# Rebalancing the five-phase GNN pipeline: ELU, second-layer diagonal and softmax normalisation moved between engines, with new per-engine orders

A Trainium2 kernel in raw Bass, reviewed for correctness before it was run.

## The reference

~~~python
import numpy as np
import jax
import jax.numpy as jnp
def _softmax(x, axis=-1):
    return jax.nn.softmax(x, axis=axis)
def _gelu(x):
    return jax.nn.gelu(x, approximate=True)
def _silu(x):
    return jax.nn.silu(x)
def _sigmoid(x):
    return jax.nn.sigmoid(x)
def _layernorm(x, axis=-1, eps=1e-05):
    m = jnp.mean(x, axis=axis, keepdims=True)
    v = jnp.var(x, axis=axis, keepdims=True)
    return (x - m) / jnp.sqrt(v + eps)
def _scatter_add(tgt, idx, src, axis=0):
    return tgt.at[idx].add(src)
def _segment_sum(src, seg, n):
    return jax.ops.segment_sum(src, seg, n)
kernel_name = 'mk_adj_preln_d2_adj_r2_6da6c8'
def setup_inputs(seed: int=0):
    np.random.seed(seed)
    _w = jnp.asarray
    def _rec_inputs():
        import jax
        import jax.numpy as jnp
        _gk = jax.random.key(seed)
        x = -1.394e-06 + 0.9999 * jax.random.normal(jax.random.fold_in(_gk, 1), (64, 128, 256), jnp.float32)
        _a = jax.random.bernoulli(jax.random.fold_in(_gk, 2), 0.03125, (64, 128, 128))
        _a = jnp.logical_or(_a, jnp.swapaxes(_a, -1, -2))
        _a = jnp.logical_or(_a, jnp.eye(128, dtype=bool))
        adj = _a.astype(jnp.int32)
        return (x, adj)
    x, adj = _rec_inputs()
    def _L0_gnn_setup():
        import jax, jax.numpy as jnp
        import numpy as np
        NEG_INF = -1000000000.0
        NEG_SLOPE = 0.2
        def gat_layer(x, mask, W, a_src, a_dst, bias, concat):
            B, N, _ = x.shape
            H, F = a_src.shape
            xl = (x @ W).reshape(B, N, H, F)
            asrc = jnp.einsum('bnhf,hf->bnh', xl, a_src)
            adst = jnp.einsum('bnhf,hf->bnh', xl, a_dst)
            e = jax.nn.leaky_relu(asrc[:, :, None, :] + adst[:, None, :, :], NEG_SLOPE)
            e = jnp.where(mask[..., None], e, NEG_INF)
            attn = jax.nn.softmax(e, axis=1)
            out = jnp.einsum('bsdh,bshf->bdhf', attn, xl)
            if concat:
                out = out.reshape(B, N, H * F)
            else:
                out = out.mean(axis=2)
            return out + bias
        key = jax.random.key(seed)
        ks = jax.random.split(key, 10)
        B, N, Din, Fh, H, Dout = (8, 512, 256, 128, 4, 256)
        s = 0.05
        return {'adj': jax.random.randint(ks[0], (B, N, N), 0, 2, dtype=jnp.int32), 'x': jax.random.normal(ks[1], (B, N, Din), dtype=jnp.float32), 'W1': jax.random.normal(ks[2], (Din, H * Fh), dtype=jnp.float32) * s, 'att_src1': jax.random.normal(ks[3], (H, Fh), dtype=jnp.float32) * s, 'att_dst1': jax.random.normal(ks[4], (H, Fh), dtype=jnp.float32) * s, 'b1': jax.random.normal(ks[5], (H * Fh,), dtype=jnp.float32) * s, 'W2': jax.random.normal(ks[6], (H * Fh, Dout), dtype=jnp.float32) * s, 'att_src2': jax.random.normal(ks[7], (1, Dout), dtype=jnp.float32) * s, 'att_dst2': jax.random.normal(ks[8], (1, Dout), dtype=jnp.float32) * s, 'b2': jax.random.normal(ks[9], (Dout,), dtype=jnp.float32) * s}
    _L0_gnn_all = _L0_gnn_setup()
    _L0_gnn_in = {k: v for k, v in _L0_gnn_all.items() if k in ('W1', 'att_src1', 'att_dst1', 'b1', 'W2', 'att_src2', 'att_dst2', 'b2')}
    del _L0_gnn_all
    def _L1_gnn_setup():
        import jax, jax.numpy as jnp
        import numpy as np
        B, N, D = (8, 512, 256)
        NH = 8
        DK = D // NH
        key = jax.random.key(seed)
        ks = jax.random.split(key, 6)
        x = jax.random.normal(ks[0], (B, N, D), dtype=jnp.float32)
        adj = jax.random.randint(ks[1], (B, N, N), 0, 2, dtype=jnp.int32)
        adj = jnp.maximum(adj, jnp.eye(N, dtype=jnp.int32)[None])
        s = 1.0 / np.sqrt(D)
        Wq = jax.random.normal(ks[2], (D, D), dtype=jnp.float32) * s
        Wk = jax.random.normal(ks[3], (D, D), dtype=jnp.float32) * s
        Wv = jax.random.normal(ks[4], (D, D), dtype=jnp.float32) * s
        Wo = jax.random.normal(ks[5], (D, D), dtype=jnp.float32) * s
        return {'x': x, 'adj': adj, 'Wq': Wq, 'Wk': Wk, 'Wv': Wv, 'Wo': Wo}
    _L1_gnn_all = _L1_gnn_setup()
    _L1_gnn_in = {k: v for k, v in _L1_gnn_all.items() if k in ('Wq', 'Wk', 'Wv', 'Wo')}
    del _L1_gnn_all
    return {'x': x, 'adj': adj, 'L0_gnn_W1': _L0_gnn_in['W1'], 'L0_gnn_att_src1': _L0_gnn_in['att_src1'], 'L0_gnn_att_dst1': _L0_gnn_in['att_dst1'], 'L0_gnn_b1': _L0_gnn_in['b1'], 'L0_gnn_W2': _L0_gnn_in['W2'], 'L0_gnn_att_src2': _L0_gnn_in['att_src2'], 'L0_gnn_att_dst2': _L0_gnn_in['att_dst2'], 'L0_gnn_b2': _L0_gnn_in['b2'], 'L1_gnn_Wq': _L1_gnn_in['Wq'], 'L1_gnn_Wk': _L1_gnn_in['Wk'], 'L1_gnn_Wv': _L1_gnn_in['Wv'], 'L1_gnn_Wo': _L1_gnn_in['Wo']}
def reference(x, adj, L0_gnn_W1, L0_gnn_att_src1, L0_gnn_att_dst1, L0_gnn_b1, L0_gnn_W2, L0_gnn_att_src2, L0_gnn_att_dst2, L0_gnn_b2, L1_gnn_Wq, L1_gnn_Wk, L1_gnn_Wv, L1_gnn_Wo):
    import jax
    import jax.numpy as jnp
    def _L0_gnn_ref(adj, x, W1, att_src1, att_dst1, b1, W2, att_src2, att_dst2, b2):
        import jax, jax.numpy as jnp
        import numpy as np
        NEG_INF = -1000000000.0
        NEG_SLOPE = 0.2
        def gat_layer(x, mask, W, a_src, a_dst, bias, concat):
            B, N, _ = x.shape
            H, F = a_src.shape
            xl = (x @ W).reshape(B, N, H, F)
            asrc = jnp.einsum('bnhf,hf->bnh', xl, a_src)
            adst = jnp.einsum('bnhf,hf->bnh', xl, a_dst)
            e = jax.nn.leaky_relu(asrc[:, :, None, :] + adst[:, None, :, :], NEG_SLOPE)
            e = jnp.where(mask[..., None], e, NEG_INF)
            attn = jax.nn.softmax(e, axis=1)
            out = jnp.einsum('bsdh,bshf->bdhf', attn, xl)
            if concat:
                out = out.reshape(B, N, H * F)
            else:
                out = out.mean(axis=2)
            return out + bias
        B, N, _ = adj.shape
        mask = (adj > 0) | jnp.eye(N, dtype=bool)[None]
        h = jax.nn.elu(gat_layer(x, mask, W1, att_src1, att_dst1, b1, concat=True))
        h = gat_layer(h, mask, W2, att_src2, att_dst2, b2, concat=False)
        return h
    def _L1_gnn_ref(x, adj, Wq, Wk, Wv, Wo):
        import jax, jax.numpy as jnp
        import numpy as np
        B, N, D = (8, 512, 256)
        NH = 8
        DK = D // NH
        b, n, d = x.shape
        sqrt_dk = jnp.asarray(np.sqrt(DK), dtype=x.dtype)
        def heads(t):
            return t.reshape(b, n, NH, DK).transpose(0, 2, 1, 3)
        q = heads(x @ Wq)
        k = heads(x @ Wk)
        v = heads(x @ Wv)
        scores = jnp.einsum('bhnd,bhmd->bhnm', q, k) / sqrt_dk
        mask = adj.astype(bool)[:, None]
        scores = jnp.where(mask, scores, -jnp.inf)
        attn = jax.nn.softmax(scores, axis=-1)
        out = jnp.einsum('bhnm,bhmd->bhnd', attn, v)
        out = out.transpose(0, 2, 1, 3).reshape(b, n, d)
        return jax.nn.relu(out) @ Wo
    h = jnp.maximum(_layernorm(x, axis=-1), 0.0)
    x = x + _L0_gnn_ref(adj, h, L0_gnn_W1, L0_gnn_att_src1, L0_gnn_att_dst1, L0_gnn_b1, L0_gnn_W2, L0_gnn_att_src2, L0_gnn_att_dst2, L0_gnn_b2)
    h = jnp.maximum(_layernorm(x, axis=-1), 0.0)
    x = x + _L1_gnn_ref(h, adj, L1_gnn_Wq, L1_gnn_Wk, L1_gnn_Wv, L1_gnn_Wo)
    return x
_drawn_inputs = setup_inputs
def setup_inputs(seed=0):
    import zlib
    import numpy as np
    out = dict(_drawn_inputs(seed))
    spreads = {}
    factors = {'L0_gnn_att_src1': 4.036,
     'L0_gnn_att_dst1': 8.0,
     'L0_gnn_att_src2': 8.0,
     'L0_gnn_att_dst2': 30.139}
    for name, (base, spread) in spreads.items():
        noise = np.random.default_rng([zlib.crc32(name.encode()), seed]).standard_normal(out[name].shape)
        drawn = base * np.exp(spread * noise) if base else spread * noise
        out[name] = jnp.asarray(drawn.astype(out[name].dtype))
    for name, factor in factors.items():
        out[name] = (out[name] * factor).astype(out[name].dtype)
    return out
~~~

## The kernel before

This version passed the check below.

~~~python
from contextlib import ExitStack
import concourse.bass as bass
from concourse import mybir
F32 = mybir.dt.float32
BF16 = mybir.dt.bfloat16
I32 = mybir.dt.int32
ALU = mybir.AluOpType
ACT = mybir.ActivationFunctionType
AX = mybir.AxisListType
EPS = 1e-5
SLOPE = 0.2
BIG = 1e30
UNROLL = 4
P_, A_, B_, C_, D_ = range(5)
class Graph:
    def __init__(self, base, unrolled, lag, count):
        self.n = base + (unrolled - lag)
        self.four = (unrolled - lag) % 4
        self.two = (unrolled - lag) % 2
        self.dma = base * 4 + 16 * ((unrolled - lag) // 4 + 1)
        self.active = not isinstance(base, int) or 0 <= self.n < count
def wait(eng, sem, value):
    if not isinstance(value, int) or value > 0:
        eng.wait_ge(sem, value)
def done(eng, sem, g):
    wait(eng, sem, g.n + 1)
def free(eng, sem, g, ring=2):
    wait(eng, sem, g.n + 1 - ring)
def gnn_kernel(nc, x, adj, W1, att_src1, att_dst1, b1, W2, att_src2, att_dst2, b2, Wq, Wk, Wv, Wo, out):
    G, N, D = x.shape
    H, F = att_src1.shape
    HF = H * F
    KD = D // 128
    NH, DK = 8, D // 8
    HALF = HF // 2 + 2 * (H // 2)
    SCALE = float(DK) ** -0.5
    ctx = ExitStack()
    with ctx:
        def sb(name, shape, dt=F32):
            return ctx.enter_context(nc.sbuf_tensor(name, shape, dt))
        def sem(name):
            return ctx.enter_context(nc.semaphore(name))
        ident = sb("ident", [128, 128])
        ident_bf = sb("ident_bf", [128, 128], BF16)
        offdiag = sb("offdiag", [128, 128])
        ones = sb("ones", [128, 128])
        minus_half = sb("minus_half", [128, 1])
        pause = sb("pause", [128, 1])
        w1 = sb("w1", [128, KD, 2, HALF])
        w2 = sb("w2", [128, H, D + 2])
        wqk = sb("wqk", [128, KD, 2, D])
        wv = sb("wv", [128, KD, D])
        wo = sb("wo", [128, KD, D])
        b1_all = sb("b1_all", [128, HF])
        b2_all = sb("b2_all", [128, D])
        att1 = sb("att1", [128, 2, HF])
        att2 = sb("att2", [128, 2, D])
        prod = sb("prod", [128, 4, HF])
        x_in = sb("x_in", [128, 4, D])
        adj_in = sb("adj_in", [128, 4, N], I32)
        mask_gat = sb("mask_gat", [128, 4, N], BF16)
        mask_mha = sb("mask_mha", [128, 4, N], BF16)
        stats = sb("stats", [128, 2, 2, 6])
        mv = sb("mv", [128, 2, 2, 2])
        var = sb("var", [128, 2, 2])
        rstd = sb("rstd", [128, 2, 2])
        z = sb("z", [128, 2, 2, D])
        hT = sb("hT", [128, 2, D])
        xl = sb("xl", [128, 2, HF])
        ab = sb("ab", [128, 2, 2, 4])
        diag = sb("diag", [128, 2, HF])
        zb = sb("zb", [128, 2, HF])
        lr = sb("lr", [128, 2, HF])
        mx = sb("mx", [128, 2, H])
        nmx = sb("nmx", [128, 2, H])
        eT = sb("eT", [128, 2, HF])
        sm = sb("sm", [128, 2, H])
        rs = sb("rs", [128, 2, H])
        eTn = sb("eTn", [128, 2, HF])
        en = sb("en", [128, 2, HF])
        ex = sb("ex", [128, 2, HF])
        ex1 = sb("ex1", [128, 2, HF])
        h1T = sb("h1T", [128, 2, HF])
        xl2 = sb("xl2", [128, 2, D])
        ab2 = sb("ab2", [128, 2, 2])
        diag2 = sb("diag2", [128, 2, N])
        zb2 = sb("zb2", [128, 2, N])
        lr2 = sb("lr2", [128, 2, N])
        mx2 = sb("mx2", [128, 2, 1])
        nmx2 = sb("nmx2", [128, 2, 1])
        eT2 = sb("eT2", [128, 2, N])
        sm2 = sb("sm2", [128, 2, 1])
        rs2 = sb("rs2", [128, 2, 1])
        en2 = sb("en2", [128, 2, N])
        x1 = sb("x1", [128, 4, D])
        h2T = sb("h2T", [128, 2, D])
        qkT = sb("qkT", [128, 2, 4, N])
        vv = sb("vv", [128, 2, NH, DK + 1])
        mx3 = sb("mx3", [128, 2, NH])
        nmx3 = sb("nmx3", [128, 2, NH])
        e3 = sb("e3", [128, 2, NH, N])
        e3T = sb("e3T", [128, 2, NH, N])
        rs3 = sb("rs3", [128, 2, NH])
        att = sb("att", [128, 2, D])
        attT = sb("attT", [128, 2, D])
        x_out = sb("x_out", [128, 4, D])
        bank = ctx.enter_context(nc.psum_tensor("bank", [128, 8, 512], F32))
        XL, EM, X2, AV, Z2, Z = bank[:, 0:2, :], bank[:, 2:4, :], bank[:, 4], bank[:, 5], bank[:, 6], bank[:, 7]
        QK, ET2, T3, V, O2, S = bank[:, 0], bank[:, 4], bank[:, 5], bank[:, 1], bank[:, 6], bank[:, 2:4, :]
        T2, ET, WO, T1, O1 = bank[:, 4], bank[:, 7], bank[:, 5], bank[:, 0], bank[:, 6]
        names = """ident_set ones_set const_set weights_in att_in w1_prod w1_set w2_prod w2_set
            masks_set stats_set mv_set var_set rstd_set z_set
            stats2_set mv2_set var2_set rstd2_set z2_set
            t1_done hT_set xl_done xl_set ab_set diag_set zsc_done zb_set lr_set mx_set nmx_set eT_set rs_set eTn_set
            et_done en_set o1_done ex_set ex1_set h1T_set x2_done xl2_set ab2_set diag2_set zsc2_done zb2_set lr2_set
            mx2_set nmx2_set eT2_set rs2_set et2_done en2_set o2_done x1_set t2_done h2T_set qk_done qkT_set v_done
            vv_set s_half s_done mx3_set nmx3_set e3_set em_done e3T_set av_done rs3_set att_set t3_done attT_set wo_done
            x_out_set""".split()
        s = {n: sem(n) for n in names}
        x_here = [sem(f"x_here{i}") for i in range(4)]
        adj_here = [sem(f"adj_here{i}") for i in range(4)]
        stored = [sem(f"stored{i}") for i in range(4)]
        def head_at(j):
            return j // 4 + (0, 4, 2, 6)[j % 4]
        def steps(eng, body):
            last = G + D_
            for t in range(2 * UNROLL):
                body([Graph(t - t % UNROLL, t % UNROLL, lag, G) for lag in range(5)])
            with eng.Fori(2 * UNROLL, G - UNROLL + 1, UNROLL) as t:
                for u in range(UNROLL):
                    body([Graph(t, u, lag, G) for lag in range(5)])
            for t in range(G, last):
                body([Graph(t - t % UNROLL, t % UNROLL, lag, G) for lag in range(5)])
        def run(body_functions, graphs):
            for function, phase in body_functions:
                if graphs[phase].active:
                    function(graphs[phase])
        block = ctx.enter_context(nc.Block())
        @block.sync
        def _(sp):
            for k in range(KD):
                sp.dma_start(w1[:, k, :, 0:HF // 2], W1[k * 128:(k + 1) * 128, :].rearrange("p (a c) -> p a c", a=2)).then_inc(s["weights_in"], 16)
            for k in range(2):
                sp.dma_start(att1[:, k, :], (att_src1, att_dst1)[k].rearrange("h f -> (h f)").partition_broadcast(128)).then_inc(s["att_in"], 16)
                sp.dma_start(att2[:, k, :], (att_src2, att_dst2)[k].rearrange("h f -> (h f)").partition_broadcast(128)).then_inc(s["att_in"], 16)
            sp.dma_start(b1_all[:, :], b1.partition_broadcast(128)).then_inc(s["weights_in"], 16)
            sp.dma_start(b2_all[:, :], b2.partition_broadcast(128)).then_inc(s["weights_in"], 16)
            sp.dma_start(w2[:, :, 0:D], W2.rearrange("(k p) n -> p k n", p=128)).then_inc(s["weights_in"], 16)
            sp.dma_start(wqk[:, :, 0, :], Wq.rearrange("(k p) n -> p k n", p=128)).then_inc(s["weights_in"], 16)
            sp.dma_start(wqk[:, :, 1, :], Wk.rearrange("(k p) n -> p k n", p=128)).then_inc(s["weights_in"], 16)
            sp.dma_start(wv[:, :, :], Wv.rearrange("(k p) n -> p k n", p=128)).then_inc(s["weights_in"], 16)
            sp.dma_start(wo[:, :, :], Wo.rearrange("(k p) n -> p k n", p=128)).then_inc(s["weights_in"], 16)
            def load(g):
                free(sp, s["x1_set"], g, 4)
                sp.dma_start(x_in[:, g.four, :], x[bass.ds(g.n, 1)].rearrange("a n d -> (a n) d")).then_inc(x_here[g.four], 16)
                free(sp, s["masks_set"], g, 4)
                sp.dma_start(adj_in[:, g.four, :], adj[bass.ds(g.n, 1)].rearrange("a n d -> (a n) d")).then_inc(adj_here[g.four], 16)
            def store(g):
                done(sp, s["x_out_set"], g)
                sp.dma_start(out[bass.ds(g.n, 1)].rearrange("a n d -> (a n) d"), x_out[:, g.four, :]).then_inc(stored[g.four], 16)
            steps(sp, lambda graphs: run([(load, P_), (store, D_)], graphs))
            for n in range(4):
                sp.wait_ge(stored[n], 16 * (G // 4))
        @block.gpsimd
        def _(pool):
            pool.memset(ident[:, :], 0.0).then_inc(s["ident_set"], 1)
            pool.memset(offdiag[:, :], -BIG).then_inc(s["ident_set"], 1)
            pool.memset(ones[:, :], 1.0).then_inc(s["ones_set"], 1)
            pool.memset(minus_half[:, :], -0.5).then_inc(s["ones_set"], 1)
            pool.memset(vv[:, :, :, DK:DK + 1], 1.0).then_inc(s["ones_set"], 1)
            pool.wait_ge(s["ident_set"], 2)
            for tile, fill in ((ident, 1.0), (offdiag, 0.0)):
                pool.affine_select(out=tile[:, :], in_=tile[:, :], compare_op=ALU.not_equal, fill=fill, base=0,
                                   pattern=[[-1, 128]], channel_multiplier=1).then_inc(s["ident_set"], 1)
            pool.wait_ge(s["ident_set"], 4)
            pool.tensor_copy(ident_bf[:, :], ident[:, :]).then_inc(s["ident_set"], 1)
            def diagonals(g):
                done(pool, s["ab_set"], g)
                free(pool, s["zsc_done"], g)
                pool.tensor_tensor(
                    diag[:, g.two, :].rearrange("p (a h n) -> p a h n", a=2, h=2),
                    ident[:, :].unsqueeze(1).unsqueeze(1).to_broadcast((128, 2, 2, N)),
                    ab[:, g.two, :, 0:2].unsqueeze(3).to_broadcast((128, 2, 2, N)), ALU.mult).then_inc(s["diag_set"], 1)
            def rsqrt(g, which, var_set, free_sem, rstd_set):
                done(pool, s[var_set], g)
                free(pool, s[free_sem], g)
                pool.tensor_tensor(rstd[:, g.two, which:which + 1], var[:, g.two, which:which + 1], minus_half[:, :], ALU.pow).then_inc(s[rstd_set], 1)
            def rsqrt1(g):
                rsqrt(g, 0, "var_set", "z_set", "rstd_set")
            def rsqrt2(g):
                rsqrt(g, 1, "var2_set", "z2_set", "rstd2_set")
            steps(pool, lambda graphs: run([(rsqrt1, P_), (diagonals, A_), (rsqrt2, B_)], graphs))
        @block.scalar
        def _(act):
            def relu1(g):
                done(act, s["t1_done"], g)
                free(act, s["xl_done"], g)
                act.activation(hT[:, g.two, :], T1[:, 0:D], ACT.Relu).then_inc(s["hT_set"], 1)
            def gat1_exp(g):
                done(act, s["nmx_set"], g)
                free(act, s["eTn_set"], g)
                for h in range(H):
                    ins = act.activation(eT[:, g.two, h * N:(h + 1) * N], lr[:, g.two, h * N:(h + 1) * N], ACT.Exp,
                                         bias=nmx[:, g.two, h:h + 1], accum_out=sm[:, g.two, h:h + 1])
                ins.then_inc(s["eT_set"], 1)
            def gat1_copy(g):
                done(act, s["et_done"], g)
                free(act, s["o1_done"], g)
                act.activation(en[:, g.two, :], ET[:, :], ACT.Copy).then_inc(s["en_set"], 1)
            def elu_exp(g):
                done(act, s["o1_done"], g)
                free(act, s["ex1_set"], g)
                act.activation(ex[:, g.two, :], O1[:, :], ACT.Exp).then_inc(s["ex_set"], 1)
            def gat2_exp(g):
                done(act, s["nmx2_set"], g)
                free(act, s["et2_done"], g)
                free(act, s["rs2_set"], g)
                act.activation(eT2[:, g.two, :], lr2[:, g.two, :], ACT.Exp, bias=nmx2[:, g.two, :],
                               accum_out=sm2[:, g.two, :]).then_inc(s["eT2_set"], 1)
            def gat2_copy(g):
                done(act, s["et2_done"], g)
                free(act, s["o2_done"], g)
                act.activation(en2[:, g.two, :], ET2[:, 0:N], ACT.Copy).then_inc(s["en2_set"], 1)
            def relu2(g):
                done(act, s["t2_done"], g)
                free(act, s["v_done"], g)
                act.activation(h2T[:, g.two, :], T2[:, 0:D], ACT.Relu).then_inc(s["h2T_set"], 1)
            def qk_copy(g):
                done(act, s["qk_done"], g)
                free(act, s["s_done"], g)
                act.activation(qkT[:, g.two, :, :], QK.rearrange("p (c n) -> p c n", c=4), ACT.Copy).then_inc(s["qkT_set"], 1)
            def mha_exp(g):
                done(act, s["nmx3_set"], g)
                free(act, s["em_done"], g)
                for h in range(NH):
                    ins = act.activation(e3[:, g.two, h, :], S[:, h // 4, (h % 4) * N:(h % 4 + 1) * N], ACT.Exp,
                                         bias=nmx3[:, g.two, h:h + 1], scale=SCALE)
                ins.then_inc(s["e3_set"], 1)
            def mha_copy(g):
                done(act, s["em_done"], g)
                free(act, s["av_done"], g)
                act.activation(e3T[:, g.two, :, :], EM.rearrange("p b (h n) -> p (b h) n", h=4), ACT.Copy).then_inc(s["e3T_set"], 1)
            def att_copy(g):
                done(act, s["t3_done"], g)
                free(act, s["wo_done"], g)
                act.activation(attT[:, g.two, :], T3[:, 0:D], ACT.Copy).then_inc(s["attT_set"], 1)
            steps(act, lambda graphs: run([
                (elu_exp, B_), (mha_copy, D_), (gat2_exp, B_), (qk_copy, C_), (gat2_copy, B_),
                (att_copy, D_), (gat1_exp, A_), (relu2, B_), (gat1_copy, A_), (relu1, P_), (mha_exp, C_),
            ], graphs))
        @block.vector
        def _(dve):
            dve.wait_ge(s["weights_in"], 16 * 9)
            dve.wait_ge(s["att_in"], 16 * 4)
            for k in range(KD):
                for j in range(2):
                    dve.tensor_tensor(prod[:, 2 * k + j, :].rearrange("p (a c) -> p a c", a=2), w1[:, k, :, 0:HF // 2],
                                      att1[:, j, :].rearrange("p (a c) -> p a c", a=2), ALU.mult).then_inc(s["w1_prod"], 1)
            dve.wait_ge(s["w1_prod"], 2 * KD)
            for k in range(KD):
                for j in range(2):
                    dve.tensor_reduce(w1[:, k, :, HF // 2 + 2 * j:HF // 2 + 2 * j + 2],
                                      prod[:, 2 * k + j, :].rearrange("p (a h f) -> p a h f", a=2, h=2), AX.X, ALU.add).then_inc(s["w1_set"], 1)
            dve.wait_ge(s["w1_set"], 2 * KD)
            for j in range(2):
                for half in range(2):
                    dve.tensor_tensor(prod[:, 2 * j + half, :].rearrange("p (a c) -> p a c", a=2), w2[:, 2 * half:2 * half + 2, 0:D],
                                      att2[:, j, :].unsqueeze(1).to_broadcast((128, 2, D)), ALU.mult).then_inc(s["w2_prod"], 1)
            dve.wait_ge(s["w2_prod"], 4)
            for j in range(2):
                dve.tensor_reduce(w2[:, :, D + j:D + j + 1], prod[:, 2 * j:2 * j + 2, :].rearrange("p b (a c) -> p b a c", a=2),
                                  AX.X, ALU.add).then_inc(s["w2_set"], 1)
            def moments(g, which, src, stats_set, mv_set, var_set):
                dve.bn_stats(stats[:, g.two, which, :], src).then_inc(s[stats_set], 1)
                done(dve, s[stats_set], g)
                dve.memset(pause[:, :], 0.0)
                dve.bn_aggr(mv[:, g.two, which, :], stats[:, g.two, which, :]).then_inc(s[mv_set], 1)
                done(dve, s[mv_set], g)
                dve.tensor_scalar(var[:, g.two, which:which + 1], mv[:, g.two, which, 1:2], EPS, None, ALU.add).then_inc(s[var_set], 1)
            def normed(g, which, src, rstd_set, free_sem, z_set):
                done(dve, s[rstd_set], g)
                free(dve, s[free_sem], g)
                dve.tensor_scalar(z[:, g.two, which, :], src, mv[:, g.two, which, 0:1], rstd[:, g.two, which:which + 1],
                                  ALU.subtract, ALU.mult).then_inc(s[z_set], 1)
            def masks(g):
                dve.wait_ge(adj_here[g.four], g.dma)
                free(dve, s["s_done"], g, 4)
                dve.tensor_scalar(mask_mha[:, g.four, :], adj_in[:, g.four, :], 0.0, -BIG, ALU.is_equal, ALU.mult)
                dve.scalar_tensor_tensor(out=mask_gat[:, g.four, :], in0=adj_in[:, g.four, :], scalar=0.0, in1=offdiag[:, :],
                                         op0=ALU.is_le, op1=ALU.mult).then_inc(s["masks_set"], 1)
            def norm1_moments(g):
                dve.wait_ge(x_here[g.four], g.dma)
                moments(g, 0, x_in[:, g.four, :], "stats_set", "mv_set", "var_set")
            def norm1_apply(g):
                normed(g, 0, x_in[:, g.four, :], "rstd_set", "t1_done", "z_set")
            def elu(g):
                done(dve, s["ex_set"], g)
                dve.tensor_scalar(ex1[:, g.two, :], ex[:, g.two, :], 1.0, 1.0, ALU.min, ALU.subtract).then_inc(s["ex1_set"], 1)
                done(dve, s["ex1_set"], g)
                free(dve, s["x2_done"], g)
                dve.tensor_tensor(h1T[:, g.two, :], O1[:, :], ex1[:, g.two, :], ALU.max).then_inc(s["h1T_set"], 1)
            def xl_evac(g):
                done(dve, s["xl_done"], g)
                free(dve, s["diag_set"], g)
                dve.tensor_copy(ab[:, g.two, :, :], XL[:, :, HF // 2:HALF]).then_inc(s["ab_set"], 1)
                free(dve, s["o1_done"], g)
                dve.tensor_tensor(xl[:, g.two, :].rearrange("p (a c) -> p a c", a=2), XL[:, :, 0:HF // 2],
                                  b1_all[:, :].rearrange("p (a c) -> p a c", a=2), ALU.add).then_inc(s["xl_set"], 1)
            def xl2_evac(g):
                done(dve, s["x2_done"], g)
                dve.tensor_copy(ab2[:, g.two, :], X2[:, D:D + 2]).then_inc(s["ab2_set"], 1)
                free(dve, s["o2_done"], g)
                dve.tensor_tensor(xl2[:, g.two, :], X2[:, 0:D], b2_all[:, :], ALU.add).then_inc(s["xl2_set"], 1)
                done(dve, s["ab2_set"], g)
                free(dve, s["zsc2_done"], g)
                dve.tensor_scalar(diag2[:, g.two, :], ident[:, :], ab2[:, g.two, 0:1], None, ALU.mult).then_inc(s["diag2_set"], 1)
            def att_norm(g):
                done(dve, s["av_done"], g)
                av = AV[:, 0:NH * (DK + 1)].rearrange("p (h c) -> p h c", h=NH)
                dve.reciprocal(rs3[:, g.two, :].unsqueeze(2), av[:, :, DK:DK + 1]).then_inc(s["rs3_set"], 1)
                done(dve, s["rs3_set"], g)
                free(dve, s["t3_done"], g)
                dve.scalar_tensor_tensor(out=att[:, g.two, :].rearrange("p (h c) -> p h c", h=NH), in0=av[:, :, 0:DK], scalar=0.0,
                                         in1=rs3[:, g.two, :].unsqueeze(2).to_broadcast((128, NH, DK)),
                                         op0=ALU.max, op1=ALU.mult).then_inc(s["att_set"], 1)
            def gat2_scores(g):
                done(dve, s["zsc2_done"], g)
                dve.tensor_scalar(zb2[:, g.two, :], Z2[:, 0:N], ab2[:, g.two, 1:2], None, ALU.add).then_inc(s["zb2_set"], 1)
                done(dve, s["zb2_set"], g)
                free(dve, s["eT2_set"], g)
                dve.scalar_tensor_tensor(out=lr2[:, g.two, :], in0=zb2[:, g.two, :], scalar=SLOPE, in1=zb2[:, g.two, :],
                                         op0=ALU.mult, op1=ALU.max).then_inc(s["lr2_set"], 1)
                done(dve, s["lr2_set"], g)
                dve.tensor_reduce(mx2[:, g.two, :], lr2[:, g.two, :], AX.X, ALU.max).then_inc(s["mx2_set"], 1)
                done(dve, s["mx2_set"], g)
                dve.tensor_scalar(nmx2[:, g.two, :], mx2[:, g.two, :], -1.0, None, ALU.mult).then_inc(s["nmx2_set"], 1)
            def gat1_scores(g):
                done(dve, s["zsc_done"], g)
                dve.tensor_tensor(zb[:, g.two, :].rearrange("p (a h n) -> p a h n", a=2, h=2),
                                  Z.rearrange("p (a h n) -> p a h n", a=2, h=2),
                                  ab[:, g.two, :, 2:4].unsqueeze(3).to_broadcast((128, 2, 2, N)), ALU.add).then_inc(s["zb_set"], 1)
                done(dve, s["zb_set"], g)
                free(dve, s["eT_set"], g)
                dve.scalar_tensor_tensor(out=lr[:, g.two, :], in0=zb[:, g.two, :], scalar=SLOPE, in1=zb[:, g.two, :],
                                         op0=ALU.mult, op1=ALU.max).then_inc(s["lr_set"], 1)
                done(dve, s["lr_set"], g)
                dve.tensor_reduce(mx[:, g.two, :], lr[:, g.two, :].rearrange("p (h n) -> p h n", h=H), AX.X, ALU.max).then_inc(s["mx_set"], 1)
                done(dve, s["mx_set"], g)
                dve.tensor_scalar(nmx[:, g.two, :], mx[:, g.two, :], -1.0, None, ALU.mult).then_inc(s["nmx_set"], 1)
            def gat2_recip(g):
                done(dve, s["eT2_set"], g)
                dve.reciprocal(rs2[:, g.two, :], sm2[:, g.two, :]).then_inc(s["rs2_set"], 1)
            def v_evac(g):
                done(dve, s["v_done"], g)
                free(dve, s["av_done"], g)
                dve.tensor_copy(vv[:, g.two, :, 0:DK], V[:, 0:D].rearrange("p (h c) -> p h c", h=NH)).then_inc(s["vv_set"], 1)
            def residual1(g):
                done(dve, s["o2_done"], g)
                done(dve, s["rs2_set"], g)
                dve.scalar_tensor_tensor(out=x1[:, g.four, :], in0=O2[:, 0:D], scalar=rs2[:, g.two, :], in1=x_in[:, g.four, :],
                                         op0=ALU.mult, op1=ALU.add).then_inc(s["x1_set"], 1)
            def norm2_moments(g):
                done(dve, s["x1_set"], g)
                moments(g, 1, x1[:, g.four, :], "stats2_set", "mv2_set", "var2_set")
            def norm2_apply(g):
                normed(g, 1, x1[:, g.four, :], "rstd2_set", "t2_done", "z2_set")
            def gat1_normalise(g):
                done(dve, s["eT_set"], g)
                dve.reciprocal(rs[:, g.two, :], sm[:, g.two, :]).then_inc(s["rs_set"], 1)
                done(dve, s["rs_set"], g)
                free(dve, s["et_done"], g)
                for h in range(H):
                    ins = dve.tensor_scalar(eTn[:, g.two, h * N:(h + 1) * N], eT[:, g.two, h * N:(h + 1) * N], rs[:, g.two, h:h + 1], None, ALU.mult)
                ins.then_inc(s["eTn_set"], 1)
            def mha_max(g):
                done(dve, s["s_done"], g)
                dve.tensor_reduce(mx3[:, g.two, :], S.rearrange("p b (h n) -> p (b h) n", h=4), AX.X, ALU.max).then_inc(s["mx3_set"], 1)
                done(dve, s["mx3_set"], g)
                free(dve, s["e3_set"], g)
                dve.tensor_scalar(nmx3[:, g.two, :], mx3[:, g.two, :], -SCALE, None, ALU.mult).then_inc(s["nmx3_set"], 1)
            def residual2(g):
                done(dve, s["wo_done"], g)
                if not isinstance(g.n, int) or g.n >= 4:
                    dve.wait_ge(stored[g.four], g.dma - 16)
                dve.tensor_tensor(x_out[:, g.four, :], WO[:, 0:D], x1[:, g.four, :], ALU.add).then_inc(s["x_out_set"], 1)
            dve.wait_ge(s["ident_set"], 5)
            steps(dve, lambda graphs: run([
                (elu, B_), (norm1_moments, P_), (masks, P_), (xl_evac, A_), (xl2_evac, B_), (norm1_apply, P_), (att_norm, D_), (gat2_scores, B_),
                (gat1_scores, A_), (gat2_recip, B_), (v_evac, C_), (residual1, B_), (norm2_moments, B_), (gat1_normalise, A_),
                (norm2_apply, B_), (mha_max, C_), (residual2, D_),
            ], graphs))
        @block.tensor
        def _(pe):
            pe.wait_ge(s["weights_in"], 16 * 9)
            pe.wait_ge(s["ident_set"], 5)
            pe.wait_ge(s["ones_set"], 3)
            pe.wait_ge(s["w1_set"], 2 * KD)
            pe.wait_ge(s["w2_set"], 2)
            def chunks(tile, g):
                return tile[:, g.two, :].rearrange("p (k n) -> p k n", n=128)
            def project1(g):
                done(pe, s["hT_set"], g)
                free(pe, s["vv_set"], g, 3)
                for a in range(2):
                    for k in range(KD):
                        ins = pe.matmul(XL[:, a, 0:HALF], chunks(hT, g)[:, k], w1[:, k, a, :], start=k == 0, stop=k == KD - 1)
                ins.then_inc(s["xl_done"], 1)
            def mha_transpose(g):
                done(pe, s["e3_set"], g)
                for h in range(NH):
                    ins = pe.transpose(EM[:, h // 4, (h % 4) * N:(h % 4 + 1) * N], e3[:, g.two, h, :], ident[:, :])
                ins.then_inc(s["em_done"], 1)
            def project2(g):
                done(pe, s["h1T_set"], g)
                free(pe, s["h2T_set"], g, 1)
                for k in range(H):
                    ins = pe.matmul(X2[:, 0:D + 2], h1T[:, g.two, k * F:(k + 1) * F], w2[:, k, :], start=k == 0, stop=k == H - 1)
                ins.then_inc(s["x2_done"], 1)
            def mha_av(g):
                done(pe, s["e3T_set"], g)
                done(pe, s["vv_set"], g)
                free(pe, s["x_out_set"], g, 1)
                for j in range(NH):
                    h = head_at(j)
                    ins = pe.matmul(AV[:, h * (DK + 1):(h + 1) * (DK + 1)], e3T[:, g.two, j, :], vv[:, g.two, h, :], start=True, stop=True)
                ins.then_inc(s["av_done"], 1)
            def scores2(g):
                done(pe, s["diag2_set"], g)
                done(pe, s["h1T_set"], g)
                pe.matmul(Z2[:, 0:N], ones[:, :], diag2[:, g.two, :], start=True, stop=False)
                pe.matmul(Z2[:, 0:N], mask_gat[:, g.four, :], ident_bf[:, :], start=False, stop=True).then_inc(s["zsc2_done"], 1)
            def scores1(g):
                done(pe, s["diag_set"], g)
                done(pe, s["masks_set"], g)
                free(pe, s["en_set"], g, 1)
                pe.matmul(Z[:, :], ones[:, :], diag[:, g.two, :], start=True, stop=False)
                pe.matmul(Z[:, :], mask_gat[:, g.four, :], ident_bf[:, :].unsqueeze(1).to_broadcast((128, H, N)),
                          start=False, stop=True).then_inc(s["zsc_done"], 1)
            def qk(g):
                done(pe, s["h2T_set"], g)
                wait(pe, s["xl_set"], min(g.n + 3, G) if isinstance(g.n, int) else g.n + 3)
                for c in range(4):
                    for k in range(KD):
                        ins = pe.matmul(QK[:, c * N:(c + 1) * N], wqk[:, k, c // 2, (c % 2) * 128:(c % 2 + 1) * 128], chunks(h2T, g)[:, k],
                                        start=k == 0, stop=k == KD - 1)
                ins.then_inc(s["qk_done"], 1)
            def transpose2(g):
                done(pe, s["eT2_set"], g)
                done(pe, s["xl2_set"], g)
                pe.transpose(ET2[:, 0:N], eT2[:, g.two, :], ident[:, :]).then_inc(s["et2_done"], 1)
            def att_transpose(g):
                done(pe, s["att_set"], g)
                for k in range(KD):
                    ins = pe.transpose(T3[:, k * N:(k + 1) * N], att[:, g.two, k * 128:(k + 1) * 128], ident[:, :])
                ins.then_inc(s["t3_done"], 1)
            def project_v(g):
                for k in range(KD):
                    ins = pe.matmul(V[:, 0:D], chunks(h2T, g)[:, k], wv[:, k, :], start=k == 0, stop=k == KD - 1)
                ins.then_inc(s["v_done"], 1)
            def aggregate2(g):
                done(pe, s["en2_set"], g)
                pe.matmul(O2[:, 0:D], en2[:, g.two, :], xl2[:, g.two, :], start=True, stop=True).then_inc(s["o2_done"], 1)
            def scores3(g, columns):
                for col in columns:
                    for b in range(2):
                        pe.matmul(S[:, b, col * N:(col + 1) * N], ident_bf[:, :], mask_mha[:, g.four, :], start=True, stop=False)
                    for b in range(2):
                        h = head_at(4 * b + col)
                        r = slice(DK * (h % 4), DK * (h % 4 + 1))
                        ins = pe.matmul(S[:, b, col * N:(col + 1) * N], qkT[r, g.two, h // 4, :], qkT[r, g.two, 2 + h // 4, :], start=False, stop=True)
                return ins
            def scores3_first(g):
                done(pe, s["qkT_set"], g)
                wait(pe, s["e3T_set"], g.n)
                scores3(g, (0, 1)).then_inc(s["s_half"], 1)
            def scores3_last(g):
                done(pe, s["s_half"], g)
                scores3(g, (2, 3)).then_inc(s["s_done"], 1)
            def norm2_transpose(g):
                done(pe, s["z2_set"], g)
                done(pe, s["en2_set"], g)
                for k in range(KD):
                    ins = pe.transpose(T2[:, k * N:(k + 1) * N], z[:, g.two, 1, k * 128:(k + 1) * 128], ident[:, :])
                ins.then_inc(s["t2_done"], 1)
            def transpose1(g):
                done(pe, s["eTn_set"], g)
                for h in range(H):
                    ins = pe.transpose(ET[:, h * N:(h + 1) * N], eTn[:, g.two, h * N:(h + 1) * N], ident[:, :])
                ins.then_inc(s["et_done"], 1)
            def project_out(g):
                done(pe, s["attT_set"], g)
                for k in range(KD):
                    ins = pe.matmul(WO[:, 0:D], chunks(attT, g)[:, k], wo[:, k, :], start=k == 0, stop=k == KD - 1)
                ins.then_inc(s["wo_done"], 1)
            def norm1_transpose(g):
                done(pe, s["z_set"], g)
                wait(pe, s["qkT_set"], g.n - 2)
                for k in range(KD):
                    ins = pe.transpose(T1[:, k * N:(k + 1) * N], z[:, g.two, 0, k * 128:(k + 1) * 128], ident[:, :])
                ins.then_inc(s["t1_done"], 1)
            def aggregate1(g):
                done(pe, s["en_set"], g)
                done(pe, s["xl_set"], g)
                wait(pe, s["x1_set"], g.n)
                for h in range(H):
                    ins = pe.matmul(O1[:, h * N:(h + 1) * N], xl[:, g.two, h * F:(h + 1) * F], en[:, g.two, h * N:(h + 1) * N], start=True, stop=True)
                ins.then_inc(s["o1_done"], 1)
            steps(pe, lambda graphs: run([
                (project1, A_), (mha_transpose, D_), (project2, B_), (mha_av, D_), (scores2, B_), (scores1, A_), (qk, C_),
                (transpose2, B_), (att_transpose, D_), (scores3_first, C_), (project_v, C_), (aggregate2, B_), (scores3_last, C_), (norm2_transpose, B_),
                (transpose1, A_), (project_out, D_), (norm1_transpose, P_), (aggregate1, A_),
            ], graphs))
_INS = ['x', 'adj', 'L0_gnn_W1', 'L0_gnn_att_src1', 'L0_gnn_att_dst1', 'L0_gnn_b1', 'L0_gnn_W2', 'L0_gnn_att_src2',
        'L0_gnn_att_dst2', 'L0_gnn_b2', 'L1_gnn_Wq', 'L1_gnn_Wk', 'L1_gnn_Wv', 'L1_gnn_Wo']
def kernel(**inputs):
    import numpy as _np
    import concourse.bacc as _bacc
    from concourse import mybir as _mybir
    from concourse.bass_utils import run_bass_kernel_spmd as _run
    nc = _bacc.Bacc("TRN2", target_bir_lowering=False, num_devices=1)
    arrays, args = {}, []
    for name in _INS:
        a = _np.ascontiguousarray(inputs[name])
        arrays[f"in_{name}_dram"] = a
        args.append(nc.dram_tensor(f"in_{name}_dram", a.shape, _mybir.dt.from_np(a.dtype), kind="ExternalInput").ap())
    shape = _np.shape(inputs["x"])
    args.append(nc.dram_tensor("out_dram", shape, _mybir.dt.float32, kind="ExternalOutput").ap())
    gnn_kernel(nc, *args)
    r = _run(nc, [arrays], core_ids=[0])
    return r.results[0]["out_dram"]
~~~

## The change

The change takes elementwise work off the vector engine. The scalar engine now computes `relu(1 - exp(x))` for the ELU, and the vector engine finishes it with one `max`. GpSimd builds `diag2` and multiplies `eT` by the reciprocal sums. The per-trip orders on the scalar, vector, GpSimd and tensor engines are rearranged to match, and `relu2` moves into phase C so that the scalar engine no longer waits at the end of phase B.

~~~diff
--- before.py
+++ after.py
@@ -180,17 +180,27 @@
                 pool.tensor_tensor(
                     diag[:, g.two, :].rearrange("p (a h n) -> p a h n", a=2, h=2),
                     ident[:, :].unsqueeze(1).unsqueeze(1).to_broadcast((128, 2, 2, N)),
                     ab[:, g.two, :, 0:2].unsqueeze(3).to_broadcast((128, 2, 2, N)), ALU.mult).then_inc(s["diag_set"], 1)
+            def diagonal2(g):
+                done(pool, s["ab2_set"], g)
+                free(pool, s["zsc2_done"], g)
+                pool.tensor_tensor(diag2[:, g.two, :], ident[:, :], ab2[:, g.two, 0:1].to_broadcast((128, N)), ALU.mult).then_inc(s["diag2_set"], 1)
+            def normalise(g):
+                done(pool, s["rs_set"], g)
+                done(pool, s["eT_set"], g)
+                free(pool, s["et_done"], g)
+                pool.tensor_tensor(eTn[:, g.two, :].rearrange("p (h n) -> p h n", h=H), eT[:, g.two, :].rearrange("p (h n) -> p h n", h=H),
+                                   rs[:, g.two, :].unsqueeze(2).to_broadcast((128, H, N)), ALU.mult).then_inc(s["eTn_set"], 1)
             def rsqrt(g, which, var_set, free_sem, rstd_set):
                 done(pool, s[var_set], g)
                 free(pool, s[free_sem], g)
                 pool.tensor_tensor(rstd[:, g.two, which:which + 1], var[:, g.two, which:which + 1], minus_half[:, :], ALU.pow).then_inc(s[rstd_set], 1)
             def rsqrt1(g):
                 rsqrt(g, 0, "var_set", "z_set", "rstd_set")
             def rsqrt2(g):
                 rsqrt(g, 1, "var2_set", "z2_set", "rstd2_set")
-            steps(pool, lambda graphs: run([(rsqrt1, P_), (diagonals, A_), (rsqrt2, B_)], graphs))
+            steps(pool, lambda graphs: run([(diagonals, A_), (diagonal2, B_), (rsqrt1, P_), (normalise, A_), (rsqrt2, B_)], graphs))
         @block.scalar
         def _(act):
             def relu1(g):
                 done(act, s["t1_done"], g)
@@ -210,8 +220,11 @@
             def elu_exp(g):
                 done(act, s["o1_done"], g)
                 free(act, s["ex1_set"], g)
                 act.activation(ex[:, g.two, :], O1[:, :], ACT.Exp).then_inc(s["ex_set"], 1)
+                done(act, s["ex_set"], g)
+                free(act, s["h1T_set"], g)
+                act.activation(ex1[:, g.two, :], ex[:, g.two, :], ACT.Relu, bias=1.0, scale=-1.0).then_inc(s["ex1_set"], 1)
             def gat2_exp(g):
                 done(act, s["nmx2_set"], g)
                 free(act, s["et2_done"], g)
                 free(act, s["rs2_set"], g)
@@ -244,10 +257,10 @@
                 done(act, s["t3_done"], g)
                 free(act, s["wo_done"], g)
                 act.activation(attT[:, g.two, :], T3[:, 0:D], ACT.Copy).then_inc(s["attT_set"], 1)
             steps(act, lambda graphs: run([
-                (elu_exp, B_), (mha_copy, D_), (gat2_exp, B_), (qk_copy, C_), (gat2_copy, B_),
-                (att_copy, D_), (gat1_exp, A_), (relu2, B_), (gat1_copy, A_), (relu1, P_), (mha_exp, C_),
+                (elu_exp, B_), (mha_copy, D_), (relu2, C_), (gat2_exp, B_), (qk_copy, C_), (gat2_copy, B_),
+                (att_copy, D_), (gat1_exp, A_), (gat1_copy, A_), (mha_exp, C_), (relu1, P_),
             ], graphs))
         @block.vector
         def _(dve):
             dve.wait_ge(s["weights_in"], 16 * 9)
@@ -293,13 +306,12 @@
                 moments(g, 0, x_in[:, g.four, :], "stats_set", "mv_set", "var_set")
             def norm1_apply(g):
                 normed(g, 0, x_in[:, g.four, :], "rstd_set", "t1_done", "z_set")
             def elu(g):
-                done(dve, s["ex_set"], g)
-                dve.tensor_scalar(ex1[:, g.two, :], ex[:, g.two, :], 1.0, 1.0, ALU.min, ALU.subtract).then_inc(s["ex1_set"], 1)
                 done(dve, s["ex1_set"], g)
                 free(dve, s["x2_done"], g)
-                dve.tensor_tensor(h1T[:, g.two, :], O1[:, :], ex1[:, g.two, :], ALU.max).then_inc(s["h1T_set"], 1)
+                dve.scalar_tensor_tensor(out=h1T[:, g.two, :], in0=ex1[:, g.two, :], scalar=-1.0, in1=O1[:, :],
+                                         op0=ALU.mult, op1=ALU.max).then_inc(s["h1T_set"], 1)
             def xl_evac(g):
                 done(dve, s["xl_done"], g)
                 free(dve, s["diag_set"], g)
                 dve.tensor_copy(ab[:, g.two, :, :], XL[:, :, HF // 2:HALF]).then_inc(s["ab_set"], 1)
@@ -310,11 +322,8 @@
                 done(dve, s["x2_done"], g)
                 dve.tensor_copy(ab2[:, g.two, :], X2[:, D:D + 2]).then_inc(s["ab2_set"], 1)
                 free(dve, s["o2_done"], g)
                 dve.tensor_tensor(xl2[:, g.two, :], X2[:, 0:D], b2_all[:, :], ALU.add).then_inc(s["xl2_set"], 1)
-                done(dve, s["ab2_set"], g)
-                free(dve, s["zsc2_done"], g)
-                dve.tensor_scalar(diag2[:, g.two, :], ident[:, :], ab2[:, g.two, 0:1], None, ALU.mult).then_inc(s["diag2_set"], 1)
             def att_norm(g):
                 done(dve, s["av_done"], g)
                 av = AV[:, 0:NH * (DK + 1)].rearrange("p (h c) -> p h c", h=NH)
                 dve.reciprocal(rs3[:, g.two, :].unsqueeze(2), av[:, :, DK:DK + 1]).then_inc(s["rs3_set"], 1)
@@ -363,16 +372,11 @@
                 done(dve, s["x1_set"], g)
                 moments(g, 1, x1[:, g.four, :], "stats2_set", "mv2_set", "var2_set")
             def norm2_apply(g):
                 normed(g, 1, x1[:, g.four, :], "rstd2_set", "t2_done", "z2_set")
-            def gat1_normalise(g):
+            def gat1_recip(g):
                 done(dve, s["eT_set"], g)
                 dve.reciprocal(rs[:, g.two, :], sm[:, g.two, :]).then_inc(s["rs_set"], 1)
-                done(dve, s["rs_set"], g)
-                free(dve, s["et_done"], g)
-                for h in range(H):
-                    ins = dve.tensor_scalar(eTn[:, g.two, h * N:(h + 1) * N], eT[:, g.two, h * N:(h + 1) * N], rs[:, g.two, h:h + 1], None, ALU.mult)
-                ins.then_inc(s["eTn_set"], 1)
             def mha_max(g):
                 done(dve, s["s_done"], g)
                 dve.tensor_reduce(mx3[:, g.two, :], S.rearrange("p b (h n) -> p (b h) n", h=4), AX.X, ALU.max).then_inc(s["mx3_set"], 1)
                 done(dve, s["mx3_set"], g)
@@ -384,11 +388,11 @@
                     dve.wait_ge(stored[g.four], g.dma - 16)
                 dve.tensor_tensor(x_out[:, g.four, :], WO[:, 0:D], x1[:, g.four, :], ALU.add).then_inc(s["x_out_set"], 1)
             dve.wait_ge(s["ident_set"], 5)
             steps(dve, lambda graphs: run([
-                (elu, B_), (norm1_moments, P_), (masks, P_), (xl_evac, A_), (xl2_evac, B_), (norm1_apply, P_), (att_norm, D_), (gat2_scores, B_),
-                (gat1_scores, A_), (gat2_recip, B_), (v_evac, C_), (residual1, B_), (norm2_moments, B_), (gat1_normalise, A_),
-                (norm2_apply, B_), (mha_max, C_), (residual2, D_),
+                (elu, B_), (xl_evac, A_), (norm1_moments, P_), (masks, P_), (xl2_evac, B_), (att_norm, D_), (gat2_scores, B_),
+                (gat1_scores, A_), (gat2_recip, B_), (norm1_apply, P_), (v_evac, C_), (gat1_recip, A_), (residual1, B_), (norm2_moments, B_),
+                (mha_max, C_), (norm2_apply, B_), (residual2, D_),
             ], graphs))
         @block.tensor
         def _(pe):
             pe.wait_ge(s["weights_in"], 16 * 9)
@@ -506,10 +510,10 @@
                     ins = pe.matmul(O1[:, h * N:(h + 1) * N], xl[:, g.two, h * F:(h + 1) * F], en[:, g.two, h * N:(h + 1) * N], start=True, stop=True)
                 ins.then_inc(s["o1_done"], 1)
             steps(pe, lambda graphs: run([
                 (project1, A_), (mha_transpose, D_), (project2, B_), (mha_av, D_), (scores2, B_), (scores1, A_), (qk, C_),
-                (transpose2, B_), (att_transpose, D_), (scores3_first, C_), (project_v, C_), (aggregate2, B_), (scores3_last, C_), (norm2_transpose, B_),
-                (transpose1, A_), (project_out, D_), (norm1_transpose, P_), (aggregate1, A_),
+                (transpose2, B_), (att_transpose, D_), (project_v, C_), (scores3_first, C_), (aggregate2, B_), (scores3_last, C_),
+                (project_out, D_), (transpose1, A_), (norm1_transpose, P_), (norm2_transpose, B_), (aggregate1, A_),
             ], graphs))
 _INS = ['x', 'adj', 'L0_gnn_W1', 'L0_gnn_att_src1', 'L0_gnn_att_dst1', 'L0_gnn_b1', 'L0_gnn_W2', 'L0_gnn_att_src2',
         'L0_gnn_att_dst2', 'L0_gnn_b2', 'L1_gnn_Wq', 'L1_gnn_Wk', 'L1_gnn_Wv', 'L1_gnn_Wo']
 def kernel(**inputs):
~~~

## The check

The check is the build for the chip, then a run in the instruction-level simulator with its race detector on. The run must end, and the outputs must be finite and agree with the reference within bounds. The ways it can end:

A. it passes
B. a data race: two accesses to the same memory (SBUF, PSUM or DRAM) that nothing orders, a PSUM bank conflict among them
C. a semaphore race: a wait that different increments can meet, or an increment or clear that is not ordered with a wait and can change what the wait sees
D. deadlock or hang: instructions wait on each other for ever, whether the build finds the cycle, the simulator stops, or the run times out
E. NaN or inf turns up in an output or on the way
F. wrong values: finite, but they differ from the reference by more than the check allows
G. a read of memory that was never written or still holds another tile's data, or an access out of bounds
H. the build refuses the kernel: no space, an operand or instruction that the hardware rules do not allow, or a check of the builder such as low-precision accumulation
I. the chip stops the program with an error

## The review, before the run

In trip t the phases hold graphs P=t, A=t-1, B=t-2, C=t-3 and D=t-4.

**`relu2` in phase C and bank 4 (riskiest).** X2, ET2 and T2 share bank 4.
- `norm2_transpose` writes T2 for graph t-3 late in trip t-1; `relu2` reads it in trip t.
- `project2` for graph t-2 overwrites the bank after `free(pe, s["h2T_set"], g, 1)`, a wait for t-2, which is exactly graph t-3 evacuated.
- Before `relu2` the scalar engine needs `o1_done` (trip t-1), `h1T_set` from an older graph, and `em_done`. PE issues `em_done` ahead of `project2`, so there is no cycle.
- `qk` for t-3 waits on the same `h2T_set`.
- The h2T slot is protected by `free(act, s["v_done"], g)`.

**`diag2` on GpSimd.**
- RAW on `ab2`: `done(pool, s["ab2_set"], g)`. The vector read in `gat2_scores` is ordered through `diag2_set`, then `zsc2_done`.
- WAR on `ab2`: `xl2_evac(n)` waits on `x2_done(n)`. PE issues that after `scores2(n-2)`, which waited for `diag2_set`, so the removed self-wait is covered.
- WAR on `diag2`: `free(pool, s["zsc2_done"], g)`.

**`normalise` on GpSimd.**
- Inputs are ordered by `rs_set` and `eT_set`, and the output slot by `et_done`.
- `gat1_exp(n)` waits for `eTn_set` of n-2. That covers the pool's read of `eT` and, through `rs_set`, the vector read of `sm`.
- `rs[n%2]` is rewritten only after `eT_set(n)`, which lies behind the same wait.
- Z in bank 7 has been read before `transpose1` writes ET: zb, nmx, `eT_set`, `eTn_set`.

**ELU.**
- `ex` now belongs to one engine, with a self-wait on `ex_set`. Its reuse is guarded by `ex1_set`.
- `ex1` reuse is guarded by `free(act, s["h1T_set"], g)`, and h1T by `x2_done`.
- `max(x, -relu(1-exp(x)))` gives x for positive x and `exp(x)-1` otherwise.
- The new vector instruction has one PSUM input, O1. `scores2` waits for `h1T_set` before reusing bank 6.

**PE reorder.**
- `project_v` now precedes `scores3_first`. It writes bank 1, while QK is in bank 0.
- The old V is evacuated because `mha_av` in the same trip waits for `vv_set` of t-4. That also holds in the tail, where `project1` is inactive.
- XL is clear through the `xl_set` wait in `qk`.
- For trips 1 and 2, before `qk` is active, `z_set` still follows `xl_evac` on the vector engine, so T1 does not overwrite an unread XL.
- `norm2_transpose` still waits for `z2_set` and `en2_set`.
- `aggregate1` still waits for `x1_set` before taking bank 6 from O2.

**Cycles.**
- Vector `gat1_recip(A)` needs `gat1_exp`, which sits behind `att_copy(D)` and `gat2_copy(B)`. In the same trip these need only `transpose2` and `att_transpose`, which are fed by earlier vector steps.
- GpSimd `normalise(A)` precedes `rsqrt2(B)`, and `gat1_recip` likewise precedes `norm2_moments`, so the orders agree.
- `norm1_apply` needs `rsqrt1`, which sits behind `diagonal2`. That needs `xl2_evac`, earlier in the vector order.
- `relu1` is last on the scalar engine. Its `t1_done` precedes `norm2_transpose` on PE, and its output is needed only in the next trip.

**Counts.** `diag2_set`, `eTn_set` and `ex1_set` each moved whole to one engine, one increment per graph. `rs_set` still gets one. The tail to t=67 runs every phase for 64 graphs.

**Operands.** GpSimd touches only SBUF, as the Trainium skill's PSUM page requires. The broadcasts match forms already in use: `to_broadcast` on a size-1 dimension, and the `rs3` pattern. All starts are at partition 0.

**Numerics.** Everything in the moved work is fp32. O1 is of order one, so `exp` does not overflow.

**Least trusted.** The float `bias=1.0` on a Relu is the first nonzero non-tensor bias in the file. The Trainium skill's ScalarE page allows immediate scale and bias, so a refusal by the builder is the main remaining doubt.

Chances: A 88%, B 4%, C 1%, D 2%, E 0.5%, F 1%, G 0.5%, H 2.5%, I 0.5%.

Forecast: A.

## The result

The version passed the check.

## Which parts matter

Each of these was run through the same check:

- the change without its part at lines 192 to 214 (from `steps(pool, lambda graphs: run([(rsqrt1, P_), (diagonals, A_), (rsqrt2`) of the kernel before: deadlocked ("DeadlockException: Deadlock detected! / simulate(): machine quiescent with 42 timeline(s) still parked — deadlock: /   core 0 I-1837: parked on DeviceAcquire { device: Engine { engine: PE, component: WAIT_STAGE }, role: OTHER, parts: DeviceParts { mask: 65535, mode: 0 } }")
- the change without its part at lines 297 to 316 (from `done(dve, s["ex_set"], g)`) of the kernel before: failed with a data race ("RaceCondition: Single-core race (core 0) / WRITE(ex1) without proper synchronization with prior op WRITE(ex1) which is DVE instruction #36, but this WRITE is only synchronized with DVE instructions through #35. / Prior Instruction I-1044 : DVE TensorScalarPtr wait:S[ex_set]>=1 out=[dt.float32@ex1_set:[[1024, 128], [1, 512]]] in=[dt.float32@ex_set:[[1024, 128], [1, 512]], 1, 1] op0=AluOpType.min reverse0=False op1=AluOpType.subtract reverse1=False apply_transpose=False is_tensor_scalar_addr=False is_scalar_tensor_tensor=False is_tensor_tensor_scan=False n")

## Why

The whole change ran clean through the build and through the simulator with its race detector. Two runs with a part left out show that the hand-offs between engines must be complete.

**Every moved producer exists.** The part at lines 192 to 214 holds the GpSimd `steps` line and the two waits and the Relu added to `elu_exp`. Without it, no code increments `diag2_set`, `eTn_set` or `ex1_set`.
- In trip 1 the tensor engine runs `project1`, `scores1`, `transpose1`, `norm1_transpose` and `aggregate1`, in that order. By the code, `done(pe, s["eTn_set"], g)` in `transpose1` is the first wait on the engine that nothing can meet.
- This is a wait with no producer, not a cycle. The tool reports a deadlock and names the PE wait stage, which fits. It does not name the semaphore.

**Every old producer is gone.** The part at lines 297 to 316 removes the vector writes of `ex1` and `diag2` and rewrites the ELU's `max`. Without it, both tiles have two writers, and each semaphore gets two increments per graph.
- The tool reports a race of two writes to `ex1`. The prior one is the old vector `min`/`subtract`, with `wait:S[ex_set]>=1`. `done` waits for `g.n + 1`, so that is graph 0.
- The only other writer of `ex1` in the code is the scalar Relu. It waits for the same `ex_set`, so nothing orders the two.
- The double writing of `diag2` is not named in the message.

**`relu2` one phase later.** X2, ET2 and T2 share bank 4. `free(pe, s["h2T_set"], g, 1)` in `project2` waits for the previous graph's `relu2`. The scalar engine now meets that in the same trip, after `elu_exp` and `mha_copy`. `mha_copy` needs `em_done`, which `mha_transpose` gives before `project2`. Had `project2` stood before `mha_transpose`, it would wait for a `relu2` behind a `mha_copy` that needs an instruction behind `project2`. Not run.

**GpSimd order against vector order.** Vector runs `norm1_apply` before `gat1_recip`, and GpSimd runs `rsqrt1` before `normalise`. If GpSimd had the last two swapped, `normalise` would wait for `rs_set` from behind `norm1_apply`. That in turn would wait for `rstd_set` from behind `normalise`. Not run.

**`project_v` without a wait of its own.** It relies on standing after `qk`, which waits for `h2T_set` and `xl_set`, and after `mha_av`, which waits for `vv_set`. Its new place keeps it behind both. Moved directly ahead of `qk`, it could, in trip 66, where `project2` is inactive and no longer waits for `h2T_set`, read `h2T` too soon. Not run.

**Slot reuse.**
- `free(act, s["eTn_set"], g)` in `gat1_exp` is unchanged. It now covers GpSimd's read of `eT` and, through `rs_set`, the vector read of `sm`.
- `ex1` is guarded by `free(act, s["h1T_set"], g)`.
- `ab2` is guarded through `diag2_set`, `scores2` and `x2_done`.

**Numbers.** For positive x, `1 - exp(x)` is negative, Relu gives 0, and the maximum is x. Otherwise the result is `exp(x) - 1`, which is not below x.

The runs do not separate the new vector, scalar and tensor orders, or the move of `relu2`. Only the pass of the whole covers them. Neither run separates the `ex1` hand-off from the `diag2` one, since each part holds both.

## On a chip

The pass does not show that the rebalancing is faster. The Trainium skill's SBUF page says that a vector instruction with two SBUF inputs contends with a GpSimd instruction that reads SBUF, and GpSimd now does more such reads. No run on a chip is shown.

## The review in hindsight

The forecast was right. The line that the runs bear out most directly is "`diag2_set`, `eTn_set` and `ex1_set` each moved whole to one engine, one increment per graph." Leaving out the new producers deadlocked, and leaving the old writers of `ex1` and `diag2` in raced on `ex1`.

The cycle check also did real work. It placed `rsqrt1` behind `diagonal2` and traced that to `xl2_evac`, earlier in the vector order. The section on `relu2` placed `em_done` ahead of `project2` before ruling out a cycle through `relu2`.

The place named as least trusted, the float `bias=1.0` on a Relu, was accepted by the build. It was called the main remaining doubt, yet H got 2.5%, less than the 4% for a data race. The review did not say what would happen if GpSimd ran `normalise` before `rsqrt1`, although its argument depends on that order. This is an omission, not an error.

## What to carry to other kernels

When work moves from one engine to another, check at least two things for each semaphore: that the new producer is actually called, and that the old write and increment are gone. Leaving out the first deadlocked here, and leaving out the second made two unordered writers of one tile. Two instructions on different engines that wait for the same semaphore are not thereby ordered against each other.
